# A change to a kernel

A Trainium2 kernel in raw Bass. Each change is traced through the code before it is run; then its result is given, and at the end why.

## The inputs

From the reference program:

~~~python
kernel_name = 'mk_sandwich_d1_jaxref_r4_2f2326'
~~~

The reference program's inputs, by name, type and shape:

~~~text
L0_attn_x: float32 [16, 512, 256]
L0_attn_Wk: float32 [256, 256]
L0_attn_Wv: float32 [256, 256]
L0_attn_Wr: float32 [256, 256]
L0_attn_Wo: float32 [256, 256]
L0_attn_spatial_decay: float32 [256]
L0_attn_spatial_first: float32 [256]
L0_attn_mix_k: float32 [256]
L0_attn_mix_v: float32 [256]
L0_attn_mix_r: float32 [256]
L0_ffn_gate_w: float32 [8, 256]
L0_ffn_gate_b: float32 [8]
L0_ffn_w1: float32 [8, 256, 256]
L0_ffn_b1: float32 [8, 256]
L0_ffn_w3: float32 [8, 256, 256]
L0_ffn_b3: float32 [8, 256]
L0_ffn_w2: float32 [8, 256, 256]
L0_ffn_b2: float32 [8, 256]
L0_ffn_ws1: float32 [512, 256]
L0_ffn_bs1: float32 [512]
L0_ffn_ws3: float32 [512, 256]
L0_ffn_bs3: float32 [512]
L0_ffn_ws2: float32 [256, 512]
L0_ffn_bs2: float32 [256]
~~~

## The kernel

This version passes the check below. Parts that the changes do not touch are left out, as marked.

~~~python
from contextlib import ExitStack
import concourse.bass as bass
from concourse import mybir
F32 = mybir.dt.float32
F32R = mybir.dt.float32r
ALU = mybir.AluOpType
ACT = mybir.ActivationFunctionType
P = 128
EPS = 1e-5
NOBODY = 1e9
def inside(s, n):
    return not isinstance(s, int) or 0 <= s < n
# ... lines 13 to 50 left out
def split_weights(nc, attn_w, mix, ffn_w, gate_w, w_hi, w_lo, wo_hi, wo_lo, w13, w2, gw):
    K, V, R = range(3)
    HERE, SHIFT, REST = range(3)
    CC, C = attn_w.shape[2:]
    W13 = w13["hi"].shape[1] * w13["hi"].shape[2] * w13["hi"].shape[3]
    with ExitStack() as ctx:
        def sb(name, shape, dt=F32):
            return ctx.enter_context(nc.sbuf_tensor(f"w_{name}", shape, dt))
# ... lines 59 to 86 left out
        def _(act):
            act.wait_ge(ffn_in, 32)
            act.activation(flat(w13["hi"][:, :, :, :]), ffn_raw[:, 0:W13], ACT.Copy).then_inc(ffn_hi_ready, 1)
            act.activation(flat(w2["hi"][:, :, :]), ffn_raw[:, W13:], ACT.Copy).then_inc(ffn_hi_ready, 1)
            act.activation(gw["hi"][:, :, :], gw_raw[:, :, :], ACT.Copy).then_inc(ffn_hi_ready, 1)
            act.wait_ge(mixed_ready, 1)
            act.activation(w_hi[:, :, :, :], w_mixed[:, :, :, :], ACT.Copy).then_inc(hi_ready, 1)
            act.activation(wo_hi[:, :, :], w_raw[:, 3, :, :], ACT.Copy).then_inc(hi_ready, 1)
        @block.gpsimd
        def _(pool):
            pool.wait_ge(ffn_hi_ready, 3)
            pool.tensor_tensor(flat(w2["lo"][:, :, :]), ffn_raw[:, W13:], words(flat(w2["hi"][:, :, :])), ALU.subtract)
            pool.tensor_tensor(gw["lo"][:, :, :], gw_raw[:, :, :], words(gw["hi"][:, :, :]), ALU.subtract)
        @block.vector
        def _(dve):
# ... lines 102 to 107 left out
            for which in (K, V, R):
                for part, c, by in ((HERE, 0, mix_c), (SHIFT, 0, unmix), (REST, 1, both)):
                    last = dve.tensor_scalar(w_mixed[:, which, part, :], w_raw[:, which, c, :],
                                             by[:, which, c:c + 1], None, ALU.mult)
            last.then_inc(mixed_ready, 1)
            dve.wait_ge(ffn_hi_ready, 1)
            dve.tensor_tensor(flat(w13["lo"][:, :, :, :]), ffn_raw[:, 0:W13], words(flat(w13["hi"][:, :, :, :])),
                              ALU.subtract)
            dve.wait_ge(hi_ready, 2)
            dve.tensor_tensor(w_lo[:, :, :, :], w_mixed[:, :, :, :], words(w_hi[:, :, :, :]), ALU.subtract)
            dve.tensor_tensor(wo_lo[:, :, :], w_raw[:, 3, :, :], words(wo_hi[:, :, :]), ALU.subtract)
def first_pass(nc, x, attn_w, mix, decay, first, ident, tri, ones, ffn_w, shared_biases, gate_w, gate_b, rank_start,
               earlier, region_start, numbers, logits, rank, count, x1_dram, shared_y, slots_x):
    SEQS, T, C = x.shape
    SUBS = T // P
    ROW = slots_x.shape[1]
    CC = C // P
    SHIFTED = C // 4
    Q = shared_biases.shape[2]
    E = gate_w.shape[2]
    assert CC == 2 and SUBS == 4 and 2 * SHIFTED == P and T == 512 and SEQS % 2 == 0 and Q == 4
    K, V, R = range(3)
    HERE, SHIFT, REST = range(3)
    with ExitStack() as ctx:
        def sb(name, shape, dt=F32):
            return ctx.enter_context(nc.sbuf_tensor(f"f_{name}", shape, dt))
# ... lines 134 to 136 left out
            return ctx.enter_context(nc.semaphore(f"f_{name}"))
        w_hi = sb("w_hi", [P, 3, 3, C], F32R)
        w_lo = sb("w_lo", [P, 3, 3, C], F32R)
        wo_hi = sb("wo_hi", [P, CC, C], F32R)
        wo_lo = sb("wo_lo", [P, CC, C], F32R)
        w13 = {h: sb(f"w13_{h}", [P, 2, CC, Q * P], F32R) for h in ("hi", "lo")}
        w2 = {h: sb(f"w2_{h}", [P, Q, C], F32R) for h in ("hi", "lo")}
        gw = {h: sb(f"gw_{h}", [P, CC, E], F32R) for h in ("hi", "lo")}
        split_weights(nc, attn_w, mix, ffn_w, gate_w, w_hi, w_lo, wo_hi, wo_lo, w13, w2, gw)
        eye = sb("eye", [P, P])
        bias = sb("bias", [P, 2, Q])
        decay_c = sb("decay_c", [P, CC])
        first_c = sb("first_c", [P, CC])
        ew = sb("ew", [P, CC])
        u = sb("u", [P, CC])
        scale_c = sb("scale_c", [P, 4, SUBS])
        x_in = [sb(f"x_in{p}", [P, SUBS, C]) for p in range(2)]
        x_res = [sb(f"x_res{p}", [P, SUBS, C]) for p in range(2)]
        xn = sb("xn", [P, SUBS, C])
        z_hi = sb("z_hi", [P, CC, T], F32R)
        z_lo = sb("z_lo", [P, CC, T], F32R)
        zs_hi = sb("zs_hi", [P, T], F32R)
        zs_lo = sb("zs_lo", [P, T], F32R)
        ek = [sb(f"ek{c}", [P, T]) for c in range(CC)]
        eku = [sb(f"eku{c}", [P, T]) for c in range(CC)]
        er = [sb(f"er{c}", [P, T]) for c in range(CC)]
        ekv = [sb(f"ekv{c}", [P, T]) for c in range(CC)]
        a_sum = [sb(f"a_sum{c}", [P, T + 1]) for c in range(CC)]
        b_sum = [sb(f"b_sum{c}", [P, T + 1]) for c in range(CC)]
        num = [sb(f"num{c}", [P, T]) for c in range(CC)]
        den = [sb(f"den{c}", [P, T]) for c in range(CC)]
        g = [sb(f"g{c}", [P, T]) for c in range(CC)]
        g_hi = sb("g_hi", [P, CC, T], F32R)
        g_lo = sb("g_lo", [P, CC, T], F32R)
        on = sb("on", [P, SUBS, C])
        x1 = [sb(f"x1{p}", [P, SUBS, C]) for p in range(2)]
        xf = [sb(f"xf{p}", [P, SUBS, ROW]) for p in range(2)]
        f_hi = [sb(f"f_hi{p}", [P, CC, T], F32R) for p in range(2)]
        f_lo = [sb(f"f_lo{p}", [P, CC, T], F32R) for p in range(2)]
        act_h = [sb(f"act_h{p}", [P, T]) for p in range(2)]
        h = [sb(f"h{p}", [P, T]) for p in range(2)]
# ... lines 178 to 185 stand in the diff
        number_s = sb("numbers", [P, SEQS * SUBS])
        lg = sb("lg", [P, SUBS, E])
        as_high = sb("as_high", [P, SUBS, E, E])
# ... lines 189 to 195 stand in the diff
        at = [[sb(f"at{p}{k}", [P, SUBS], mybir.dt.uint32) for k in range(2)] for p in range(2)]
        scratch = sb("scratch", [P, 2])
        LN_X, LN_O, LN_X1 = range(3)
        stats = [[sb(f"stats{k}{p}", [P, SUBS, 6]) for p in range(2)] for k in range(3)]
        sums = [[sb(f"sums{k}{p}", [P, SUBS, 2]) for p in range(2)] for k in range(3)]
        half_diff = [[sb(f"half_diff{k}{p}", [P, SUBS]) for p in range(2)] for k in range(3)]
        var = [[sb(f"var{k}{p}", [P, SUBS]) for p in range(2)] for k in range(3)]
        mean = [[sb(f"mean{k}{p}", [P, SUBS]) for p in range(2)] for k in range(3)]
        rstd = [[sb(f"rstd{k}{p}", [P, SUBS]) for p in range(2)] for k in range(3)]
        offset = [sb(f"offset{p}", [P, SUBS]) for p in range(2)]
        k_ps = psum("k_ps", [P, T])
        v_ps = psum("v_ps", [P, T])
        r_ps = psum("r_ps", [P, T])
        h1_ps = psum("h1_ps", [P, T])
        h3_ps = psum("h3_ps", [P, T])
        turn_ps = psum("turn_ps", [P, CC, T])
        o_ps = turn_ps[:, :, :].rearrange("p a (b n) -> p (a b) n", n=C)
        shared_ps = psum("shared_ps", [P, T])
        y_ps = shared_ps[:, :].rearrange("p (j n) -> p j n", n=C)
        logits_ps = shared_ps[:, 0:SUBS * E].rearrange("p (j e) -> p j e", e=E)
        rank_ps = logits_ps
        total_ps = shared_ps[:, SUBS * E:(SUBS + 1) * E]
        consts_in = sem("consts_in")
        consts_done = sem("consts_done")
        zs_cleared = sem("zs_cleared")
        u_ready = sem("u_ready")
        ew_ready = sem("ew_ready")
        x_loaded = [sem(f"x_loaded{p}") for p in range(2)]
        res_loaded = [sem(f"res_loaded{p}") for p in range(2)]
        stats_ready = [sem(f"stats_ready{k}") for k in range(3)]
        scales_ordered = [sem(f"scales_ordered{k}") for k in range(3)]
        rstd_ready = [sem(f"rstd_ready{k}") for k in range(3)]
        offset_ready = sem("offset_ready")
        xn_ready = sem("xn_ready")
        turned = sem("turned")
        zhi_ready = sem("zhi_ready")
        zlo_ready = sem("zlo_ready")
        zs_ready = sem("zs_ready")
        kvr_done = sem("kvr_done")
        exps_ready = sem("exps_ready")
        ekv_ready = sem("ekv_ready")
# ... lines 237 to 240 left out
        rec_ready = sem("rec_ready")
        g_ready = sem("g_ready")
        ghi_ready = sem("ghi_ready")
        glo_ready = sem("glo_ready")
        o_done = sem("o_done")
        on_ready = sem("on_ready")
        x1_ready = sem("x1_ready")
        xf_ready = sem("xf_ready")
        x1_stored = [sem(f"x1_stored{p}") for p in range(2)]
        f_turned = sem("f_turned")
        fhi_ready = sem("fhi_ready")
        flo_ready = sem("flo_ready")
        inner_done = sem("inner_done")
        silu_ready = sem("silu_ready")
        h_ready = sem("h_ready")
        hhi_ready = sem("hhi_ready")
        hlo_ready = sem("hlo_ready")
        y_done = sem("y_done")
        y_read = sem("y_read")
        y_stored = [sem(f"y_stored{half}") for half in range(2)]
        logits_done = sem("logits_done")
        logits_read = sem("logits_read")
        ranking = sem("ranking")
        mask_ready = sem("mask_ready")
        counted = sem("counted")
        counts_read = sem("counts_read")
        placing = sem("placing")
        at_ready = sem("at_ready")
        scratch_ready = sem("scratch_ready")
        held = sem("held")
        sent = [sem(f"sent{p}") for p in range(2)]
        CONSTS = 11
        RANK_STEPS, PLACE_STEPS = 6, 3
        block = ctx.enter_context(nc.Block())
        LOOP = (6, SEQS - 2)
        END = SEQS + 4
        def by_tiles(rows):
            return rows.rearrange("(j p) c -> p j c", p=P)
        @block.sync
        def _(sp):
            sp.dma_start(eye[:, :], ident).then_inc(consts_in, 16)
# ... lines 282 to 289 stand in the diff
                .then_inc(consts_in, 16)
            sp.dma_start(count[:, :], region_start.to_broadcast([P, E])).then_inc(consts_in, 16)
            sp.dma_start(number_s[:, :], numbers).then_inc(consts_in, 16)
            def body(i, par):
                s = i - 4
                if inside(s, SEQS):
                    for half in range(2):
                        sp.wait_ge(y_read, 2 * s + half + 1)
                        at = (s * 2 + half) * (T // 2)
                        sp.dma_start(by_tiles(shared_y[bass.ds(at, T // 2), :]), y[half][:, :, :])\
                            .then_inc(y_stored[half], 16)
                n = i + 2
                if inside(n, SEQS):
                    wait(sp, xn_ready, n - 1)
                    sp.dma_start(x_in[par][:, :, :], by_tiles(x[n, :, :])).then_inc(x_loaded[par], 16)
                if inside(i, SEQS):
                    wait(sp, x1_ready, i - 1)
                    sp.dma_start(x_res[par][:, :, :], by_tiles(x[i, :, :])).then_inc(res_loaded[par], 16)
                s = i - 1
                if inside(s, SEQS):
                    sp.wait_ge(x1_ready, s + 1)
                    sp.dma_start(by_tiles(x1_dram[s, :, :]), x1[1 - par][:, :, :]).then_inc(x1_stored[1 - par], 16)
                s = i + 1
                if inside(s, SEQS):
                    for ready, z, zs in ((zhi_ready, z_hi[:, 0, :].bitcast(F32), zs_hi[:, :].bitcast(F32)),
                                         (zlo_ready, z_lo[:, 0, :].bitcast(F32), zs_lo[:, :].bitcast(F32))):
                        sp.wait_ge(ready, s + 1)
                        sp.dma_start(zs[0:SHIFTED, 1:T], z[0:SHIFTED, 0:T - 1]).then_inc(zs_ready, 16)
                        sp.dma_start(zs[SHIFTED:P, 0:T - 1], z[SHIFTED:P, 1:T]).then_inc(zs_ready, 16)
            steps(sp, body, -2, *LOOP, END)
            for p in range(2):
                sp.wait_ge(x1_stored[p], 16 * (SEQS // 2))
                sp.wait_ge(y_stored[p], 16 * SEQS)
                sp.wait_ge(sent[p], 16 * 2 * SUBS * (SEQS // 2))
        @block.tensor
        def _(pe):
            pe.wait_ge(consts_in, 16 * CONSTS)
            def turn(s):
                if not inside(s, SEQS):
                    return
                pe.wait_ge(xn_ready, s + 1)
                wait(pe, on_ready, min(s - 1, SEQS) if isinstance(s, int) else s - 1)
                for c in range(CC):
                    for j in range(SUBS):
                        last = pe.transpose(turn_ps[:, c, j * P:(j + 1) * P], xn[:, j, c * P:(c + 1) * P], eye[:, :])
                last.then_inc(turned, 1)
            def kvr(s, c):
                if not inside(s, SEQS):
                    return
# ... lines 339 to 356 stand in the diff
                    return
                pe.wait_ge(glo_ready, 2 * s + 2)
                wait(pe, zlo_ready, min(s + 2, SEQS) if isinstance(s, int) else s + 2)
                for j in range(SUBS):
                    n = 0
                    for c in range(CC):
                        for a, w in ((g_hi, wo_hi), (g_lo, wo_hi), (g_hi, wo_lo)):
                            last = pe.matmul(o_ps[:, j, :], a[:, c, j * P:(j + 1) * P], w[:, c, :],
                                             start=(n == 0), stop=(n == 5))
                            n += 1
                last.then_inc(o_done, 1)
            def turn_xf(s, p, c):
                if not inside(s, SEQS):
                    return
                if c == 0:
                    pe.wait_ge(xf_ready, s + 1)
                    wait(pe, counts_read, s)
                    wait(pe, y_read, 2 * s - 2)
                else:
                    pe.wait_ge(flo_ready, 2 * s + 1)
                for j in range(SUBS):
                    last = pe.transpose(shared_ps[:, j * P:(j + 1) * P], xf[p][:, j, c * P:(c + 1) * P], eye[:, :])
                last.then_inc(f_turned, 1)
            def route(s, p):
                if not inside(s, SEQS):
                    return
                pe.wait_ge(flo_ready, 2 * s + 2)
                for j in range(SUBS):
                    n = 0
                    for c in range(CC):
                        for a, w in ((f_hi, gw["hi"]), (f_lo, gw["hi"]), (f_hi, gw["lo"])):
                            last = pe.matmul(logits_ps[:, j, :], a[p][:, c, j * P:(j + 1) * P], w[:, c, :],
                                             start=(n == 0), stop=(n == 5))
                            n += 1
                last.then_inc(logits_done, 1)
            def count_tokens(s):
                if not inside(s, SEQS):
                    return
                pe.wait_ge(mask_ready, s + 1)
                wait(pe, y_read, 2 * s - 1)
                for j in range(SUBS):
                    for n in range(j):
                        pe.matmul(rank_ps[:, j, :], ones_s[:, :], mask[:, n, :], start=(n == 0), stop=False)
                    pe.matmul(rank_ps[:, j, :], tri_s[:, :], mask[:, j, :], start=(j == 0), stop=True)
                for n in range(SUBS):
                    last = pe.matmul(total_ps, ones_s[:, :], mask[:, n, :], start=(n == 0), stop=(n == SUBS - 1))
                last.then_inc(counted, 1)
            def inner(s, p, q):
# ... lines 405 to 410 left out
                for which, out in ((0, h1_ps), (1, h3_ps)):
                    n = 0
                    for c in range(CC):
                        for a, b in ((w13["hi"], f_hi), (w13["hi"], f_lo), (w13["lo"], f_hi)):
                            last = pe.matmul(out[:, :], a[:, which, c, q * P:(q + 1) * P], b[p][:, c, :],
# ... lines 416 to 418 left out
            def outer(s, half):
# ... lines 420 to 427 left out
                for j in range(SUBS // 2):
                    n = 0
                    at = (half * (SUBS // 2) + j) * P
                    for q in range(Q):
                        for a, b in ((h_hi, w2["hi"]), (h_lo, w2["hi"]), (h_hi, w2["lo"])):
                            last = pe.matmul(y_ps[:, j, :], a[:, q, at:at + P], b[:, q, :],
# ... lines 434 to 453 left out
        def _(act):
            act.wait_ge(consts_in, 16 * CONSTS)
            act.activation(ew[:, :], decay_c[:, :], ACT.Exp, scale=1.0 / T).then_inc(ew_ready, 1)
            act.wait_ge(u_ready, 1)
            def exps(s, c):
# ... lines 459 to 462 left out
                act.activation(ek[c][:, :], k_ps[:, :], ACT.Exp).then_inc(exps_ready, 1)
                act.activation(eku[c][:, :], k_ps[:, :], ACT.Exp, bias=u[:, c:c + 1]).then_inc(exps_ready, 1)
                act.activation(er[c][:, :], r_ps[:, :], ACT.Exp, scale=-1.0).then_inc(exps_ready, 1)
            def high(s):
# ... lines 467 to 470 left out
                if not isinstance(s, int) or s > 0:
                    act.wait_ge(zs_ready, 64 * s)
                act.activation(z_hi[:, :, :], turn_ps[:, :, :], ACT.Copy).then_inc(zhi_ready, 1)
            def g_high(s, c):
                if not inside(s, SEQS):
                    return
                act.wait_ge(g_ready, 2 * s + c + 1)
                wait(act, o_done, s)
                act.activation(g_hi[:, c, :], g[c][:, :], ACT.Copy).then_inc(ghi_ready, 1)
# ... lines 480 to 487 left out
                                          scale=rstd[LN_X1][p][:, j:j + 1])
                last.then_inc(xf_ready, 1)
            def f_high(s, p, c):
                if not inside(s, SEQS):
                    return
                act.wait_ge(f_turned, 2 * s + c + 1)
                wait(act, inner_done, (s - 1) * Q)
                wait(act, logits_done, s - 1)
                act.activation(f_hi[p][:, c, :], shared_ps[:, :], ACT.Copy).then_inc(fhi_ready, 1)
            def silu(s, q):
                if not inside(s, SEQS):
                    return
                act.wait_ge(inner_done, s * Q + q + 1)
                wait(act, h_ready, s * Q + q - 1)
                act.activation(act_h[q % 2][:, :], h1_ps[:, :], ACT.Silu, bias=bias[:, 0, q:q + 1])\
                    .then_inc(silu_ready, 1)
            def h_high(s, q):
                if not inside(s, SEQS):
                    return
                act.wait_ge(h_ready, s * Q + q + 1)
                wait(act, y_done, 2 * s)
                act.activation(h_hi[:, q, :], h[q % 2][:, :], ACT.Copy).then_inc(hhi_ready, 1)
            def read_y(s, half):
                if not inside(s, SEQS):
                    return
                act.wait_ge(y_done, 2 * s + half + 1)
                if not isinstance(s, int) or s > 0:
                    act.wait_ge(y_stored[half], 16 * s)
                act.activation(y[half][:, :, :], y_ps, ACT.Copy).then_inc(y_read, 1)
            def body(i, par):
                h_high(i - 4, 3)
                f_high(i - 3, 1 - par, 1)
                exps(i, 0)
                read_y(i - 4, 0)
                normalise_x1(i - 2, par)
                exps(i, 1)
                silu(i - 3, 0)
                g_high(i, 0)
                read_y(i - 4, 1)
                h_high(i - 3, 0)
                silu(i - 3, 1)
                high(i + 1)
                h_high(i - 3, 1)
                silu(i - 3, 2)
                g_high(i, 1)
                f_high(i - 2, par, 0)
                h_high(i - 3, 2)
                silu(i - 3, 3)
            steps(act, body, -1, *LOOP, END)
        @block.vector
        def _(dve):
            dve.memset(zs_hi[0:SHIFTED, 0:1].bitcast(F32), 0.0)
            dve.memset(zs_hi[SHIFTED:P, T - 1:T].bitcast(F32), 0.0)
            dve.memset(zs_lo[0:SHIFTED, 0:1].bitcast(F32), 0.0)
            dve.memset(zs_lo[SHIFTED:P, T - 1:T].bitcast(F32), 0.0)
            for c in range(CC):
                dve.memset(a_sum[c][:, 0:1], 0.0)
# ... lines 545 to 550 stand in the diff
                for j in range(SUBS):
                    last = dve.bn_stats(stats[k][p][:, j, :], src[:, j, :])
                last.then_inc(stats_ready[k], 1)
            def normalise(k, s, p, out, src):
                dve.wait_ge(rstd_ready[k], s + 1)
                for j in range(SUBS):
                    last = dve.tensor_scalar(out[:, j, :], src[:, j, :], mean[k][p][:, j:j + 1],
                                             rstd[k][p][:, j:j + 1], ALU.subtract, ALU.mult)
                return last
            def moments_x(s, p):
                if inside(s, SEQS):
                    dve.wait_ge(x_loaded[p], landed(s, p))
                    moments(LN_X, s, p, x_in[p])
            def normalise_x(s, p):
                if inside(s, SEQS):
                    wait(dve, turned, s)
                    normalise(LN_X, s, p, xn, x_in[p]).then_inc(xn_ready, 1)
            def low(s):
                if inside(s, SEQS):
                    dve.wait_ge(zhi_ready, s + 1)
                    dve.tensor_tensor(z_lo[:, :, :], turn_ps[:, :, :], z_hi[:, :, :].bitcast(F32),
                                      ALU.subtract).then_inc(zlo_ready, 1)
            def scans(s, c):
                if not inside(s, SEQS):
                    return
                dve.wait_ge(exps_ready, 6 * s + 3 * c + 2)
                dve.tensor_tensor(ekv[c][:, :], ek[c][:, :], v_ps[:, :], ALU.mult).then_inc(ekv_ready, 1)
                dve.tensor_tensor(num[c][:, :], eku[c][:, :], v_ps[:, :], ALU.mult).then_inc(v_used, 1)
                wait(dve, bd_ready, 2 * s + c - 1)
                dve.tensor_tensor_scan(b_sum[c][:, 1:T + 1], ew[:, c:c + 1].to_broadcast([P, T]), ek[c][:, :],
                                       0.0, ALU.mult, ALU.add)
                dve.wait_ge(ekv_ready, 2 * s + c + 1)
                dve.tensor_tensor_scan(a_sum[c][:, 1:T + 1], ew[:, c:c + 1].to_broadcast([P, T]), ekv[c][:, :],
                                       0.0, ALU.mult, ALU.add).then_inc(scans_ready, 1)
            def denominator(s, c):
                if not inside(s, SEQS):
                    return
                dve.wait_ge(exps_ready, 6 * s + 3 * c + 3)
# ... lines 589 to 600 stand in the diff
                if inside(s, SEQS):
                    dve.wait_ge(o_done, s + 1)
                    moments(LN_O, s, p, o_ps)
            def normalise_o(s, p):
                if inside(s, SEQS):
                    wait(dve, x1_ready, s)
                    normalise(LN_O, s, p, on, o_ps).then_inc(on_ready, 1)
            def moments_x1(s, p):
                if inside(s, SEQS):
                    dve.wait_ge(x1_ready, s + 1)
                    moments(LN_X1, s, p, x1[p])
            def f_low(s, p, c):
                if inside(s, SEQS):
                    dve.wait_ge(fhi_ready, 2 * s + c + 1)
                    dve.tensor_tensor(f_lo[p][:, c, :], shared_ps[:, :], f_hi[p][:, c, :].bitcast(F32),
                                      ALU.subtract).then_inc(flo_ready, 1)
            def product(s, q):
                if not inside(s, SEQS):
                    return
                dve.wait_ge(silu_ready, s * Q + q + 1)
                wait(dve, hlo_ready, s * Q + q - 1)
                dve.scalar_tensor_tensor(out=h[q % 2][:, :], in0=h3_ps[:, :], scalar=bias[:, 1, q:q + 1],
                                         in1=act_h[q % 2][:, :], op0=ALU.add, op1=ALU.mult).then_inc(h_ready, 1)
            def by_rows(v, n):
                return v[:, None, :].to_broadcast([P, SUBS, n])
            def rank_experts(s):
                if not inside(s, SEQS):
                    return
                tiles = bass.ds(s * SUBS, SUBS)
                def then(ins, n):
                    ins.then_inc(ranking, 1)
                    dve.wait_ge(ranking, s * RANK_STEPS + n)
                dve.wait_ge(logits_done, s + 1)
                dve.tensor_tensor(lg[:, :, :], logits_ps, by_rows(gate_bias, E), ALU.add).then_inc(logits_read, 1)
                dve.wait_ge(logits_read, s + 1)
                then(dve.tensor_tensor(as_high[:, :, :, :], lg[:, :, None, :].to_broadcast([P, SUBS, E, E]),
                                       lg[:, :, :, None].to_broadcast([P, SUBS, E, E]), ALU.is_ge), 1)
                then(dve.tensor_tensor(as_high[:, :, :, :], as_high[:, :, :, :],
                                       earlier_s[:, :, :, :].to_broadcast([P, SUBS, E, E]), ALU.mult), 2)
                dve.tensor_reduce(before_it[:, :, :], as_high[:, :, :, :], mybir.AxisListType.X, ALU.add)
                then(dve.tensor_reduce(after_it[:, :, :], as_high[:, :, :, :].rearrange("p j a b -> p j b a"),
                                       mybir.AxisListType.X, ALU.add), 3)
                then(dve.tensor_tensor(before_it[:, :, :], before_it[:, :, :], after_it[:, :, :], ALU.subtract), 4)
                then(dve.tensor_tensor(rank_now[:, :, :], before_it[:, :, :], by_rows(start_s, E), ALU.add), 5)
                dve.tensor_scalar(mask[:, :, :], rank_now[:, :, :], 2.0, None, ALU.is_lt).then_inc(mask_ready, 1)
                dve.tensor_copy(rank[:, tiles, :], rank_now[:, :, :])
                then(dve.tensor_copy(logits[:, tiles, :], lg[:, :, :]), 6)
            def place(s, p):
                if not inside(s, SEQS):
                    return
                def then(ins, n):
                    ins.then_inc(placing, 1)
                    dve.wait_ge(placing, s * PLACE_STEPS + n)
                dve.wait_ge(counted, s + 1)
                then(dve.tensor_tensor(pos[:, :, :], rank_ps, by_rows(count, E), ALU.add), 1)
                dve.tensor_tensor(count[:, :], count[:, :], total_ps, ALU.add).then_inc(counts_read, 1)
                for k in range(2):
                    last = dve.scalar_tensor_tensor(out=picked[k][:, :, :], in0=rank_now[:, :, :], scalar=float(k),
                                                    in1=pos[:, :, :], op0=ALU.is_equal, op1=ALU.mult)
                then(last, 2)
                for k in range(2):
                    last = dve.tensor_reduce(slot[k][:, :], picked[k][:, :, :], mybir.AxisListType.X, ALU.add)
                then(last, 3)
                wait(dve, sent[p], landed(s - 2, p, 2 * SUBS))
                for k in range(2):
                    dve.tensor_copy(at[p][k][:, :], slot[k][:, :])
                dve.tensor_copy(xf[p][:, :, C + 1], slot[0][:, :])
                dve.tensor_copy(xf[p][:, :, C], number_s[:, bass.ds(s * SUBS, SUBS)]).then_inc(at_ready, 1)
            def body(i, par):
                product(i - 4, 3)
                f_low(i - 3, 1 - par, 1)
                moments_x(i + 1, 1 - par)
                moments_x1(i - 2, par)
                rank_experts(i - 3)
# ... lines 675 to 692 stand in the diff
            scale_constants(pool, scale_c, C, consts_done)
            pool.wait_ge(zs_cleared, 1)
            pool.memset(scratch[:, :], 0.0).then_inc(scratch_ready, 1)
            pool.wait_ge(scratch_ready, 1)
            def inverse_std(k, s, p):
                if not inside(s, SEQS):
                    return
                pool.wait_ge(stats_ready[k], s + 1)
                if k == LN_X1:
                    wait(pool, xf_ready, s - 1)
                layernorm_scales(pool, scale_c, stats[k][p], sums[k][p], half_diff[k][p], var[k][p], mean[k][p],
                                 rstd[k][p], scales_ordered[k], s, rstd_ready[k], negative=(k == LN_X1))
                if k == LN_X1:
                    pool.wait_ge(rstd_ready[k], s + 1)
                    pool.tensor_tensor(offset[p][:, :], mean[k][p][:, :], rstd[k][p][:, :], ALU.mult)\
                        .then_inc(offset_ready, 1)
            def running_sums(s, c):
                if not inside(s, SEQS):
                    return
                pool.wait_ge(scans_ready, 2 * s + c + 1)
                pool.tensor_tensor(num[c][:, :], num[c][:, :], a_sum[c][:, 0:T], ALU.add)
                wait(pool, g_ready, 2 * s + c - 1)
                pool.tensor_tensor(den[c][:, :], b_sum[c][:, 0:T], eku[c][:, :], ALU.add).then_inc(bd_ready, 1)
            def g_low(s, c):
                if not inside(s, SEQS):
                    return
                pool.wait_ge(ghi_ready, 2 * s + c + 1)
                pool.tensor_tensor(g_lo[:, c, :], g[c][:, :], g_hi[:, c, :].bitcast(F32), ALU.subtract)\
                    .then_inc(glo_ready, 1)
            def add_x(s, p):
                if not inside(s, SEQS):
                    return
                pool.wait_ge(on_ready, s + 1)
                pool.wait_ge(res_loaded[p], landed(s, p))
                wait(pool, x1_stored[p], landed(s - 2, p))
                wait(pool, xf_ready, s - 1)
                pool.tensor_tensor(x1[p][:, :, :], on[:, :, :], x_res[p][:, :, :], ALU.add).then_inc(x1_ready, 1)
            def h_low(s, q):
                if not inside(s, SEQS):
                    return
                pool.wait_ge(hhi_ready, s * Q + q + 1)
                pool.tensor_tensor(h_lo[:, q, :], h[q % 2][:, :], h_hi[:, q, :].bitcast(F32), ALU.subtract)\
                    .then_inc(hlo_ready, 1)
            def send(s, p, k, tiles):
                if not inside(s, SEQS):
                    return
                for j in tiles:
                    pool.indirect_dma_start(out=slots_x[:, :],
                                            out_offset=bass.IndirectOffsetOnAxis(ap=at[p][k][:, j:j + 1], axis=0),
                                            in_=xf[p][:, j, :], in_offset=None).then_inc(sent[p], 16)
            def body(i, par):
                h_low(i - 4, 3)
                send(i - 4, par, 1, (0, 1, 2, 3))
                inverse_std(LN_X1, i - 2, par)
                running_sums(i, 0)
                inverse_std(LN_O, i - 1, 1 - par)
                inverse_std(LN_X, i + 1, 1 - par)
                if inside(i - 3, SEQS):
                    hold(pool, scratch, held, i - 3, (at_ready, i - 2))
                send(i - 3, 1 - par, 0, (0, 1))
                running_sums(i, 1)
                h_low(i - 3, 0)
                g_low(i, 0)
                add_x(i - 1, 1 - par)
                h_low(i - 3, 1)
                send(i - 3, 1 - par, 0, (2, 3))
                g_low(i, 1)
                h_low(i - 3, 2)
            steps(pool, body, -1, *LOOP, END)
def expert_tiles(nc, tiles, parts, slots, dst, weights, biases, ident, own_rows, tile_of):
    C = dst.shape[1]
    ROW = slots.shape[1]
    CC, SUBS = C // P, 4
    T = SUBS * P
    INNER = parts * P
    W13, W2 = 2 * CC * INNER, parts * C
    E = biases.shape[0]
    with ExitStack() as ctx:
        def sb(label, shape, dt=F32):
            return ctx.enter_context(nc.sbuf_tensor(f"e_{label}", shape, dt))
        def psum(label, shape):
            return ctx.enter_context(nc.psum_tensor(f"e_{label}", shape, F32))
        def sem(label):
            return ctx.enter_context(nc.semaphore(f"e_{label}"))
        eye = sb("eye", [P, P])
        w_raw = [sb(f"w_raw{p}", [P, W13 + W2]) for p in range(2)]
        w13_hi = [sb(f"w13_hi{p}", [P, 2, CC, INNER], F32R) for p in range(2)]
        w13_lo = [sb(f"w13_lo{p}", [P, 2, CC, INNER], F32R) for p in range(2)]
        w2_hi = [sb(f"w2_hi{p}", [P, parts, C], F32R) for p in range(2)]
        w2_lo = [sb(f"w2_lo{p}", [P, parts, C], F32R) for p in range(2)]
        bias = [sb(f"bias{p}", [P, 2, parts]) for p in range(2)]
        x_in = [sb(f"x_in{p}", [P, SUBS, ROW]) for p in range(2)]
        z_hi = [sb(f"z_hi{p}", [P, CC, T], F32R) for p in range(2)]
        z_lo = [sb(f"z_lo{p}", [P, CC, T], F32R) for p in range(2)]
        act_h = [sb(f"act_h{p}", [P, T]) for p in range(2)]
        h = [sb(f"h{p}", [P, T]) for p in range(2)]
        h_hi = [sb(f"h_hi{p}", [P, parts, T], F32R) for p in range(2)]
        h_lo = [sb(f"h_lo{p}", [P, parts, T], F32R) for p in range(2)]
        y = [sb(f"y{p}", [P, SUBS, C]) for p in range(2)]
        own_s = sb("own_rows", [P, SUBS])
        start_now = sb("start_now", [P, 1])
        own = sb("own", [P, SUBS])
        second = sb("second", [P, SUBS])
        row_next = [sb(f"row_next{p}", [P, SUBS]) for p in range(2)]
        row_at = [sb(f"row_at{p}", [P, SUBS], mybir.dt.uint32) for p in range(2)]
        scratch = sb("scratch", [P, 2])
        turn_ps = psum("turn_ps", [P, CC, T])
        h1_ps = [psum(f"h1_ps{p}", [P, T]) for p in range(2)]
        h3_ps = [psum(f"h3_ps{p}", [P, T]) for p in range(2)]
        y_ps = psum("y_ps", [P, SUBS, C])
        consts_in = sem("consts_in")
        w_loaded = [sem(f"w_loaded{p}") for p in range(2)]
# ... lines 805 to 831 left out
        def _(sp):
            sp.dma_start(eye[:, :], ident).then_inc(consts_in, 16)
            sp.dma_start(own_s[:, :], own_rows).then_inc(consts_in, 16)
            def body(i, par):
                n = i + 2
                if inside(n, tiles):
                    at = sp.value_load(tile_of["slot"][0:1, bass.ds(n, 1)], min_val=0, max_val=slots.shape[0] - T)
                    wait(sp, turned, n - 1)
                    wait(sp, rows_read, n - 1)
                    sp.dma_start(x_in[par][:, :, :], slots[bass.ds(at, T), :].rearrange("(j p) c -> p j c", p=P))\
# ... lines 842 to 857 left out
        def _(pe):
            pe.wait_ge(consts_in, 32)
# ... lines 860 to 869 left out
            def inner(s, p, q):
# ... lines 871 to 877 left out
                for which, out in ((0, h1_ps[q % 2]), (1, h3_ps[q % 2])):
                    n = 0
                    for c in range(CC):
                        for a, b in ((w13_hi, z_hi), (w13_hi, z_lo), (w13_lo, z_hi)):
                            last = pe.matmul(out[:, :], a[p][:, which, c, q * P:(q + 1) * P], b[p][:, c, :],
# ... lines 883 to 909 left out
        def _(act):
# ... lines 911 to 921 left out
            def high(s, p):
# ... lines 923 to 926 left out
                act.activation(z_hi[p][:, :, :], turn_ps[:, :, :], ACT.Copy).then_inc(zhi_ready, 1)
# ... lines 928 to 953 left out
        def _(dve):
            dve.wait_ge(consts_in, 32)
            def low(s, p):
                if inside(s, tiles):
                    dve.wait_ge(zhi_ready, s + 1)
                    dve.tensor_tensor(z_lo[p][:, :, :], turn_ps[:, :, :], words(z_hi[p][:, :, :]), ALU.subtract)\
# ... lines 960 to 972 left out
            def product(s, p, q):
                if not inside(s, tiles):
                    return
                dve.wait_ge(silu_ready, s * parts + q + 1)
                wait(dve, hlo_ready, s * parts + q - 1)
                dve.scalar_tensor_tensor(out=h[q % 2][:, :], in0=h3_ps[q % 2][:, :], scalar=bias[p][:, 1, q:q + 1],
                                         in1=act_h[q % 2][:, :], op0=ALU.add, op1=ALU.mult).then_inc(h_ready, 1)
# ... lines 980 to 1001 left out
            def body(i, par):
                product(i, par, 0)
# ... lines 1004 to 1009 left out
                for q in range(1, parts):
                    product(i, par, q)
            steps(dve, body, -1, *LOOP, tiles + 1)
        @block.gpsimd
        def _(pool):
            def h_low(s, p, q):
                if not inside(s, tiles):
                    return
                pool.wait_ge(hhi_ready, s * parts + q + 1)
                pool.tensor_tensor(h_lo[p][:, q, :], h[q % 2][:, :], words(h_hi[p][:, q, :]), ALU.subtract)\
                    .then_inc(hlo_ready, 1)
# ... lines 1021 to 1030 left out
            def body(i, par):
                for q in range(parts):
                    h_low(i, par, q)
                send(i - 1, 1 - par)
            steps(pool, body, 0, *LOOP, tiles + 1)
def close_routing(nc, logits, rank, count, gates, tile_of, limits, region_start, SLOT_TILE, slots_x):
    _, NT, E = logits.shape
# ... lines 1038 to 1041 left out
    with ExitStack() as ctx:
        def sb(label, shape, dt=F32):
            return ctx.enter_context(nc.sbuf_tensor(f"r_{label}", shape, dt))
# ... lines 1045 to 1073 left out
        def _(sp):
            sp.dma_start(limits_s[:, :], limits.to_broadcast([P, STEPS])).then_inc(in_ready, 16)
            sp.dma_start(region_s[:, :], region_start.to_broadcast([P, E])).then_inc(in_ready, 16)
            def clear(at):
                sp.dma_start(slots_x[bass.ds(at, SLOT_TILE), :].rearrange("(j p) c -> p j c", p=P), nobody[:, :, :])\
# ... lines 1079 to 1094 left out
        def _(dve):
# ... lines 1096 to 1133 left out
            then(dve.reciprocal(top[:, :], top[:, :]))
# ... lines 1135 to 1142 left out
def combine(nc, x1_dram, shared, expert_y, gates, out_biases, ident, out):
    C = x1_dram.shape[1]
    SUBS = 4
    T = SUBS * P
    tiles = x1_dram.shape[0] // T
    G = gates["all"].shape[2]
    with ExitStack() as ctx:
        def sb(label, shape, dt=F32):
            return ctx.enter_context(nc.sbuf_tensor(f"c_{label}", shape, dt))
# ... lines 1152 to 1172 left out
        consts_in = sem("consts_in")
# ... lines 1174 to 1194 left out
        def _(sp):
            sp.dma_start(eye[:, :], ident).then_inc(consts_in, 16)
            sp.dma_start(b_out[:, :], out_biases).then_inc(consts_in, 16)
# ... lines 1198 to 1207 left out
        def _(pe):
            pe.wait_ge(consts_in, 32)
# ... lines 1210 to 1309 left out
def sandwich(nc, x, attn_w, mix, decay, first, ident, tri, ones, limits, rank_start, earlier, region_start, own_rows,
             ffn_w, expert_biases, shared_biases, gate_w, gate_b, out_biases, numbers, out):
    B, T, C = x.shape
    TOKENS = B * T
    E = gate_w.shape[2]
# ... lines 1315 to 1323 left out
    with ExitStack() as ctx:
        def sb(label, shape, dt=F32):
            return ctx.enter_context(nc.sbuf_tensor(label, shape, dt))
# ... lines 1327 to 1335 left out
        first_pass(nc, x, attn_w, mix, decay, first, ident, tri, ones, ffn_w[:, shared_at:COLS], shared_biases,
# ... lines 1337 to 1342 left out
def kernel(**inputs):
# ... lines 1344 to 1358 left out
    arrays = {
# ... lines 1360 to 1365 left out
        "tri": _np.triu(_np.ones((128, 128), _np.float32), 1),
        "ones": _np.ones((128, 128), _np.float32),
# ... lines 1368 to 1378 left out
        "earlier": _np.tril(_np.ones((8, 8), _np.float32), -1).reshape(1, 64),
# ... lines 1380 to 1390 left out
~~~

## The check

Each version is built for the chip and then run in the instruction-level simulator with its race detector on. The run must end, and the outputs must be finite and agree with the reference within bounds. A version can fail by a data race, a semaphore race, a deadlock, NaN or inf, wrong values, a read of memory that it has not written, or a refusal by the build. The simulator fills memory that was never written with NaN and refuses most reads of bytes that still belong to an earlier tile.

## Change 1, to the kernel above

~~~diff
--- before.py
+++ after.py
@@ -178,8 +178,10 @@
         h_hi = sb("h_hi", [P, Q, T], F32R)
         h_lo = sb("h_lo", [P, Q, T], F32R)
         y = [sb(f"y{half}", [P, SUBS // 2, C]) for half in range(2)]
-        tri_s = sb("tri", [P, P])
-        ones_s = sb("ones", [P, P])
+        tri_in = sb("tri_in", [P, P])
+        ones_in = sb("ones_in", [P, P])
+        tri_s = sb("tri", [P, P], F32R)
+        ones_s = sb("ones", [P, P], F32R)
         gate_bias = sb("gate_bias", [P, E])
         start_s = sb("rank_start", [P, E])
         earlier_s = sb("earlier", [P, 1, E, E])
@@ -189,7 +191,7 @@
         before_it = sb("before_it", [P, SUBS, E])
         after_it = sb("after_it", [P, SUBS, E])
         rank_now = sb("rank_now", [P, SUBS, E])
-        mask = sb("mask", [P, SUBS, E])
+        mask = sb("mask", [P, SUBS, E], F32R)
         pos = sb("pos", [P, SUBS, E])
         picked = [sb(f"picked{k}", [P, SUBS, E]) for k in range(2)]
         slot = [sb(f"slot{k}", [P, SUBS]) for k in range(2)]
@@ -282,8 +284,8 @@
             sp.dma_start(decay_c[:, :], decay).then_inc(consts_in, 16)
             sp.dma_start(first_c[:, :], first).then_inc(consts_in, 16)
             sp.dma_start(bias[:, :, :], shared_biases).then_inc(consts_in, 16)
-            sp.dma_start(tri_s[:, :], tri).then_inc(consts_in, 16)
-            sp.dma_start(ones_s[:, :], ones).then_inc(consts_in, 16)
+            sp.dma_start(tri_in[:, :], tri).then_inc(consts_in, 16)
+            sp.dma_start(ones_in[:, :], ones).then_inc(consts_in, 16)
             sp.dma_start(gate_bias[:, :], gate_b.to_broadcast([P, E])).then_inc(consts_in, 16)
             sp.dma_start(start_s[:, :], rank_start.to_broadcast([P, E])).then_inc(consts_in, 16)
             sp.dma_start(earlier_s[:, 0, :, :].rearrange("p a b -> p (a b)"), earlier.to_broadcast([P, E * E]))\
@@ -339,18 +341,17 @@
                 if c == 0:
                     pe.wait_ge(zhi_ready, s + 1)
                     pe.wait_ge(zlo_ready, s + 1)
-                    pe.wait_ge(zs_ready, 64 * (s + 1))
                 wait(pe, exps_ready, 6 * s + 3 * c)
                 wait(pe, v_used, 2 * s + c)
-                for which, out in ((K, k_ps), (V, v_ps), (R, r_ps)):
-                    n = 0
-                    for part, hi, lo in ((HERE, z_hi[:, 0, :], z_lo[:, 0, :]),
-                                         (REST, z_hi[:, 1, :], z_lo[:, 1, :]),
-                                         (SHIFT, zs_hi[:, :], zs_lo[:, :])):
-                        for w, z in ((w_hi, hi), (w_hi, lo), (w_lo, hi)):
+                for part, hi, lo in ((HERE, z_hi[:, 0, :], z_lo[:, 0, :]),
+                                     (REST, z_hi[:, 1, :], z_lo[:, 1, :]),
+                                     (SHIFT, zs_hi[:, :], zs_lo[:, :])):
+                    if c == 0 and part == SHIFT:
+                        pe.wait_ge(zs_ready, 64 * (s + 1))
+                    for which, out in ((K, k_ps), (V, v_ps), (R, r_ps)):
+                        for n, (w, z) in enumerate(((w_hi, hi), (w_hi, lo), (w_lo, hi))):
                             last = pe.matmul(out[:, :], w[:, which, part, c * P:(c + 1) * P], z,
-                                             start=(n == 0), stop=(n == 8))
-                            n += 1
+                                             start=(part == HERE and n == 0), stop=(part == SHIFT and n == 2))
                 last.then_inc(kvr_done, 1)
             def project(s):
                 if not inside(s, SEQS):
@@ -545,6 +546,8 @@
                 last = dve.memset(b_sum[c][:, 0:1], 0.0)
             last.then_inc(zs_cleared, 1)
             dve.wait_ge(consts_in, 16 * CONSTS)
+            dve.tensor_copy(tri_s[:, :], tri_in[:, :])
+            dve.tensor_copy(ones_s[:, :], ones_in[:, :])
             dve.tensor_scalar(u[:, :], first_c[:, :], 1.0 / T, None, ALU.mult).then_inc(u_ready, 1)
             dve.wait_ge(ew_ready, 1)
             def moments(k, s, p, src):
@@ -589,12 +592,15 @@
                 dve.wait_ge(bd_ready, 2 * s + c + 1)
                 dve.scalar_tensor_tensor(out=den[c][:, :], in0=er[c][:, :], scalar=1.0, in1=den[c][:, :],
                                          op0=ALU.add, op1=ALU.mult).then_inc(den_ready, 1)
-            def gate(s, c):
+            def invert(s, c, at):
                 if not inside(s, SEQS):
                     return
                 dve.wait_ge(den_ready, 2 * s + c + 1)
-                dve.reciprocal(den[c][:, :], den[c][:, :]).then_inc(rec_ready, 1)
-                dve.wait_ge(rec_ready, 2 * s + c + 1)
+                dve.reciprocal(den[c][:, at], den[c][:, at]).then_inc(rec_ready, 1)
+            def gate(s, c, n):
+                if not inside(s, SEQS):
+                    return
+                dve.wait_ge(rec_ready, 3 * s + n)
                 wait(dve, glo_ready, 2 * s + c - 1)
                 dve.tensor_tensor(g[c][:, :], num[c][:, :], den[c][:, :], ALU.mult).then_inc(g_ready, 1)
             def moments_o(s, p):
@@ -675,18 +681,21 @@
                 scans(i, 0)
                 moments_o(i - 1, 1 - par)
                 denominator(i, 0)
-                gate(i, 0)
+                invert(i, 0, slice(0, T))
+                gate(i, 0, 1)
                 normalise_o(i - 1, 1 - par)
                 place(i - 3, 1 - par)
                 product(i - 3, 0)
                 scans(i, 1)
                 normalise_x(i + 1, 1 - par)
+                product(i - 3, 1)
                 denominator(i, 1)
-                product(i - 3, 1)
-                gate(i, 1)
+                invert(i, 1, slice(0, T // 2))
                 product(i - 3, 2)
                 low(i + 1)
                 f_low(i - 2, par, 0)
+                invert(i, 1, slice(T // 2, T))
+                gate(i, 1, 3)
             steps(dve, body, -1, *LOOP, END)
         @block.gpsimd
         def _(pool):
~~~

### Trace

1. Hunks in order.
 - Allocation: `tri_in`, `ones_in` added as [128,128] F32; `tri_s`, `ones_s` become F32R.
 - `mask` becomes F32R.
 - SP: two constant DMAs now land in `tri_in`, `ones_in`.
 - PE `kvr`: `part` becomes the outer loop, `which` the inner one; the `zs_ready` wait moves to just before the SHIFT part; banks `k_ps`, `v_ps`, `r_ps`.
 - DVE preamble: two `tensor_copy` into `tri_s`, `ones_s`.
 - DVE: `gate` is split into `invert(s, c, at)` and `gate(s, c, n)`; `rec_ready` now counts 3 per sequence.
 - DVE `body`: `product(i - 3, 1)` goes before `denominator(i, 1)`; the second half of `invert(i, 1)` and `gate(i, 1, 3)` go after `low(i + 1)` and `f_low(i - 2, par, 0)`.

2. Constants. The number of DMAs that increment `consts_in` is unchanged, so `CONSTS = 11` still fits. DVE passes `dve.wait_ge(consts_in, 16 * CONSTS)` before it reads `tri_in` and `ones_in`, so both have landed. Does PE read `tri_s` before the copy? PE uses it in `count_tokens`, after `pe.wait_ge(mask_ready, s + 1)`. That increment sits on a DVE `tensor_scalar` issued much later than the copies, and the Trainium skill's PSUM page describes the VectorE queue as strict FIFO. The intervening `then(...)` waits put real completions between them too. No early read follows.

3. Operand types. In `count_tokens` both operands are now F32R (`ones_s` or `tri_s` with `mask`), the same pairing and the same width E that `route` uses with `f_hi` and `gw["hi"]`. The values are 0 and 1, which lose nothing at lower precision. `mask` is written by `tensor_scalar` directly as F32R, as `z_lo` is by `tensor_tensor`. The output stays an F32 PSUM region. Legal by the forms already present.

4. Space. Growth is 2 × 512 = 1024 bytes per partition. The outer tensors of `sandwich` are not printed, so a total cannot be formed.

5. `kvr` flags. The order for one c is HERE with K, V, R, then REST, then SHIFT. For each output, `start` is true at HERE, n=0 only, and `stop` at SHIFT, n=2 only; nine matmuls per output as before. Three groups are open at once, but each [128,512] F32 output fills its own 2 KiB bank, so no `start` clears another group's bits. Sums are right up to the order of addition, which is also the old order of parts.

6. `kvr` waits. HERE and REST read `z_hi`, `z_lo`, covered by the `zhi_ready` and `zlo_ready` waits. SHIFT reads `zs_hi`, `zs_lo`; for c=0 the wait is `zs_ready >= 64*(s+1)`, four DMAs of 16 each. For c=1 it has already passed on the same queue. `exps_ready` and `v_used` still precede the first write to the banks. `kvr_done` still rides on the last matmul. The wait in `high` for `kvr_done` is in left-out lines; it is not altered by the diff.

7. `rec_ready` values. Sequence 0: `invert(0,0)` gives 1, `gate(0,0,1)` waits for 1; `invert(0,1,0:256)` gives 2; `invert(0,1,256:512)` gives 3; `gate(0,1,3)` waits for 3. Sequence 5: 16, then 17 and 18, with waits 16 and 18. All increments and waits are on DVE. The halves 0:256 and 256:512 cover `den[1]`, each after `den_ready >= 2s+2`. Counts agree.

8. Moving `product(i - 3, 1)` ahead of `denominator(i, 1)`: it needs `silu_ready >= 4(i-3)+2`. ACT reaches `silu(i - 3, 1)` after `g_high(i, 0)` and `h_high(i - 3, 0)`. These need `gate(i, 0)` and `product(i - 3, 0)`, both earlier on DVE. `read_y(i - 4, 1)` lies between as well, but it lay before this silu already and its need for PE work of sequence i-4 does not depend on the two DVE calls swapped, as far as printed lines show.

9. Moving `gate(i, 1, 3)` behind `low(i + 1)`: `low` needs `zhi_ready >= i+2` from `high(i + 1)`. ACT issues `high(i + 1)` before `g_high(i, 1)`, so that part does not close a circle. `product(i - 3, 2)` needs `silu(i - 3, 2)`, also ahead of `g_high(i, 1)` on ACT.

10. Moving it behind `f_low(i - 2, par, 0)`: which ACT call feeds that? `f_low` has `dve.wait_ge(fhi_ready, 2 * s + c + 1)`, fed by `f_high`. The ACT body, untouched by the diff, reads `g_high(i, 1)` and then `f_high(i - 2, par, 0)`. `g_high` has `act.wait_ge(g_ready, 2 * s + c + 1)`, fed only by `gate`.

11. Run the trips. i = -1, 0 and 1: `f_low(i - 2, ...)` has s = -3, -2, -1, outside, and returns; `gate(0,1)` and `gate(1,1)` run, leaving `g_ready` = 4. i = 2: `gate(2,0,1)` makes it 5. DVE passes `low(3)` and reaches `f_low(0, par, 0)`, waiting for `fhi_ready >= 1`. ACT reaches `g_high(2, 1)`, waiting for `g_ready >= 6`. The sixth increment is on `gate(2, 1, 3)`, behind the stalled `f_low` on DVE. The first `fhi_ready` increment is on `f_high(0, par, 0)`, behind the stalled `g_high` on ACT.

12. Could `fhi_ready` be 1 already? The other ACT call, `f_high(i - 3, 1 - par, 1)`, at i=2 has s = -1 and returns; at earlier i too. So it is 0. Could the boundary trip be skipped? `LOOP = (6, SEQS - 2)` implies sequences 0 and 2 exist, and trip 2 is before the loop with integer i. Before the change `gate(i, 1)` stood ahead of `low` and `f_low`, so the circle did not exist. A middle trip has the same circle: `f_low(i-2)` needs 2i-3 and only `f_high(i-2, par, 0)` supplies it.

13. Weighing: the constants, the F32R types, the `kvr` flags and the `rec_ready` counts hold on the printed lines. The DVE/ACT circle at i = 2 is met on every schedule, since both queues issue in order and each awaited increment sits behind the other engine's wait. The forecast is that the run stops without ending: a deadlock.

Verdict before the run: it deadlocks (chance of passing: 2 in 100).

### Result

The version deadlocked.

~~~text
DeadlockException: Deadlock detected!
simulate(): machine quiescent with 27 timeline(s) still parked — deadlock:
  core 0 I-166: parked on SemWait { wait: SyncWait { sync_type: semaphore, id: 144, ant_name: Some("f_x1_ready"), wait_mode: sem_ge_imm, wait_value: Some(3), wait_reg: None }, receive_overhead_ns: 0 }
  core 0 I-3100: parked on SemWait { wait: SyncWait { sync_type: semaphore, id: 139, ant_name: Some("f_g_ready"), wait_mode: sem_ge_imm, wait_value: Some(6), wait_reg: None }, receive_overhead_ns: 4 }
  core 0 I-3948: parked on SemWait { wait: SyncWait { sync_type: semaphore, id: 149, ant_name: Some("f_fhi_ready"), wait_mode: sem_ge_imm, wait_value: Some(1), wait_reg: None }, receive_overhead_ns: 7 }
  core 0 I-5213: parked on SemWait { wait: SyncWait { sync_type: semaphore, id: 140, ant_name: Some("f_ghi_ready"), wait_mode: sem_ge_imm, wait_value: Some(6), wait_reg: None }, receive_overhead_ns: 35 }
[cut]
~~~

## Trying a fix

Steps 10 and 11 found this: I-3100 is ACT's `f_g_ready` wait for 6, I-3948 DVE's `f_fhi_ready` wait for 1; the printed message is cut. `gate(i, 1, 3)` must precede `f_low(i - 2, par, 0)`; reordering DVE leaves ACT's order intact.

~~~diff
--- before.py
+++ after.py
@@ -694,7 +694,7 @@
                 product(i - 3, 2)
                 low(i + 1)
-                f_low(i - 2, par, 0)
                 invert(i, 1, slice(T // 2, T))
                 gate(i, 1, 3)
+                f_low(i - 2, par, 0)
             steps(dve, body, -1, *LOOP, END)
         @block.gpsimd
~~~

`g_high(i, 1)` gets its increment before DVE waits for `f_high(i - 2, par, 0)`, so the circle is open. `product(i - 3, 2)` and `low(i + 1)` still precede the gate, but their ACT suppliers precede `g_high(i, 1)`. The `rec_ready` counts and space stay unchanged. Left-out waits in `exps` and `high`, or a race hidden by the early stop, remain the risk; a pass is likely. Chance of passing: 90 in 100.

The patched version passed the check.

The pass confirms that `gate(i, 1, 3)` ahead of `f_low(i - 2, par, 0)` removes the circle; the patched version was not run on a chip. The patch cures the fault and adds no wait. It gives up only the place of the second half of `invert` and of the gate behind `f_low`; they stay behind `low(i + 1)`. That the gate "must" precede `f_low` holds with the ACT `body` as it stands. Putting `f_high(i - 2, par, 0)` ahead of `g_high(i, 1)` there would open this two-engine circle too. Whether that version would run to the end cannot be told here: `f_high` waits for `f_turned` from PE, `project(i)` on PE waits for `glo_ready`, which needs `g_high(i, 1)`, and the order of those calls on PE is in left-out lines.

## Why change 1 failed

The rule is in-order issue with blocking waits: nothing queued behind a blocked wait can release it. The Trainium skill's PSUM page calls the ScalarE and VectorE queues strict FIFO. Before the change `gate(i, 1)` stood ahead of `low(i + 1)` and `f_low(i - 2, par, 0)`, so ACT could pass `g_high(i, 1)` and reach `f_high(i - 2, par, 0)`. A chip would hang too (not run).

The trace in hindsight. The forecast before the run was right. Steps 10 and 11 decided it, and step 12 carries it to a middle trip: 2(i-2)+1 = 2i-3. Steps 6 and 8 leaned on left-out lines and said so; step 4 could form no total. The patched version keeps the F32R constants and mask, the reordered `kvr`, and the `rec_ready` counts of 3 per sequence, so the simulator's pass settles the doubts of steps 2, 3, 5 and 7 for the check, though not for a chip. No run tested those hunks alone.

To carry over. When a semaphore's producer is moved later on one in-order queue past another wait, find that wait's producer and check that it does not depend on the moved increment, either by being queued behind its consumer or through the waits of further engines.
